# A change to a kernel

A Trainium2 kernel in raw Bass. Each change is traced through the code before it is run; then its result is given, and at the end why.

## The inputs

The reference program's inputs, by name, type and shape:

~~~text
L0_attn_x: float32 [16, 256, 128]
L0_attn_qkv_w: float32 [128, 384]
L0_attn_qkv_b: float32 [384]
L0_attn_out_w: float32 [128, 128]
L0_attn_out_b: float32 [128]
L0_attn_g_attn: float32 [128]
L0_attn_b_attn: float32 [128]
L0_attn_g1: float32 [128]
L0_attn_b1: float32 [128]
L0_attn_g2: float32 [128]
L0_attn_b2: float32 [128]
L0_attn_w_ctx: float32 [128, 128]
L0_attn_w_x: float32 [128, 128]
L0_attn_b_inl: float32 [128]
L0_attn_ff_w1: float32 [128, 512]
L0_attn_ff_b1: float32 [512]
L0_attn_ff_w2: float32 [512, 128]
L0_attn_ff_b2: float32 [128]
L0_ffn_up: float32 [8, 256, 128]
L0_ffn_gate: float32 [8, 256, 128]
L0_ffn_down: float32 [8, 128, 256]
L0_ffn_router: float32 [8, 128]
L0_ffn_w_up_s: float32 [256, 128]
L0_ffn_w_gate_s: float32 [256, 128]
L0_ffn_w_down_s: float32 [128, 256]
L0_c: float32 [16, 128]
L0_wmod: float32 [128, 768]
L1_attn_Wp: float32 [128, 40]
L1_attn_bp: float32 [40]
L1_attn_Wv: float32 [128, 128]
L1_attn_Wo: float32 [128, 128]
L1_ffn_router_w: float32 [128, 8]
L1_ffn_up_w: float32 [7, 128, 512]
L1_ffn_gate_w: float32 [7, 128, 512]
L1_ffn_down_w: float32 [7, 512, 128]
L1_ffn_shared_up_w: float32 [128, 512]
L1_ffn_shared_gate_w: float32 [128, 512]
L1_ffn_shared_down_w: float32 [512, 128]
L1_c: float32 [16, 128]
L1_wmod: float32 [128, 768]
~~~

## The kernel

This version passes the check below. Parts that the changes do not touch are left out, as marked.

~~~python
import concourse.bass as bass
from concourse import mybir
from contextlib import ExitStack
FP32 = mybir.dt.float32
BF16 = mybir.dt.bfloat16
ALU = mybir.AluOpType
ACT = mybir.ActivationFunctionType
AX_X = mybir.AxisListType.X
P = 128
BATCH, SEQ, D = 16, 256, 128
TOK = BATCH * SEQ
CH = 512
NCH = TOK // CH
BPC = CH // SEQ
# ... lines 15 to 18 left out
STEPS, DT = 8, 0.1
EPS = 1e-5
E0, HID0 = 8, 256
E1, HID1, R1 = 7, 512, 8
ALPHA = 2.0
TILES = TOK // P
SLOTS = TILES + 7
SLOTS_AT = (SLOTS, SLOTS - 1)
ROW = D + 2
TURNED = D + 8
RING, OUTS = 12, 8
SQ = P // 32
def adaln_kernel(nc, a):
    ctx = ExitStack()
    with ctx:
        def sb(name, shape, dt=FP32):
            return ctx.enter_context(nc.sbuf_tensor(name, shape, dt))
        def sem(name):
            return ctx.enter_context(nc.semaphore(name))
        X = sb("X", [P, TOK])
        H = sb("H", [P, TILES * TURNED])
        N = sb("N", [P, TOK])
        ATT = sb("ATT", [P, TOK])
        XS = sb("XS", [P, TOK])
        V = N
        ident = sb("ident", [P, P])
# ... lines 45 to 50 stand in the diff
        qmask = sb("qmask", [P, 4])
        prefix = sb("prefix", [P, P])
        before = sb("before", [P, P])
        ones = sb("ones", [P, P])
        rank = sb("rank", [P, 8])
        upto = sb("upto", [P, 8, 8])
        tile_starts = sb("tile_starts", [P, 40])
        tile_ids = sb("tile_ids", [P, 40])
        beforeb = sb("beforeb", [P, P], BF16)
        onesb = sb("onesb", [P, P], BF16)
        keep = sb("keep", [P, 8, TILES])
        token_ids = sb("token_ids", [P, TILES], mybir.dt.int32)
        wqkv = sb("wqkv", [P, 3 * D])
        wout = sb("wout", [P, 2, D])
        wctx = sb("wctx", [P, D])
        wx = sb("wx", [P, D])
        wxs = sb("wxs", [P, D])
        w1 = sb("w1", [P, FF])
        w2 = sb("w2", [P, FF // P, D])
        cols = sb("cols", [P, 16])
        b1c = sb("b1c", [P, FF // P])
        vb = sb("vb", [P, 2, D])
        cT = sb("cT", [P, 2, BATCH])
        sc = sb("sc", [P, 2, BATCH])
        wmod = sb("wmod", [P, 2, 6 * D])
        mod = sb("mod", [P, 2, 6, BATCH])
        gsg = sb("gsg", [P, 4, BATCH])
        gab = sb("gab", [P, 4, BATCH])
        g1s = sb("g1s", [P, 2])
        wpv = sb("wpv", [P, HEADS1 * DEPTH + D])
        bp = sb("bp", [P, 2, HEADS1 * DEPTH])
        wo1 = sb("wo1", [P, 2, D])
        region = sb("region", [P, 2 * (E0 + 1) * HID0])
        VAW = 2 * HEADS0 * 32 + 32
        va1 = region[:, 0:8 * HEADS1 * 32].rearrange("p (a n h c) -> p a n h c", a=4, n=2, c=32)
        up0 = region[:, 0:(E0 + 1) * HID0].rearrange("p (e h) -> p e h", e=E0 + 1)
        gate0 = region[:, (E0 + 1) * HID0:].rearrange("p (e h) -> p e h", e=E0 + 1)
        down0 = sb("down0", [P, E0 + 1, HID0 // P, D])
        up1 = H[:, 0:(E1 + 1) * HID1].rearrange("p (e h) -> p e h", e=E1 + 1)
        gate1 = ATT[:, 0:(E1 + 1) * HID1].rearrange("p (e h) -> p e h", e=E1 + 1)
        down1 = XS[:, 0:(E1 + 1) * HID1].rearrange("p (e j d) -> p e j d", e=E1 + 1, d=D)
        turnw = sb("turnw", [P, 2, TURNED])
        sqb = sb("sqb", [P, 4, CH])
        rsb = sb("rsb", [P, 4, CH])
        xnb = sb("xnb", [P, 4, CH])
        qm = sb("qm", [P, 3, 4, SEQ])
        kf = sb("kf", [P, 3, SEQ])
        selb = sb("selb", [P, 4, P], BF16)
        mxs = sb("mxs", [P, 2, 2, 4, 4, HD0])
        high = mxs[:, :, :, :, :, :].rearrange("p c n j g s -> p (c n j g s)").bitcast(BF16)
        high = high.rearrange("p (c n k h) -> p c n k h", c=2, n=2, h=2)[:, :, :, :, 1]
        mrow = sb("mrow", [P, 2, 3 * P], BF16)
        pr = sb("pr", [P, 6 * P])
        qs = sb("qs", [P, 2, SEQ])
        av = [sqb[:, (b + 1) % 2, :] for b in range(BATCH)]
        rec, ao = rsb[:, 0, :], xnb[:, 0, :]
        lf, lw = qm[:, :, 0:2, :], qm[:, :, 2:4, :]
        av1, rec1, ao1 = sqb[:, 0:2, :], rsb[:, 0:2, :], xnb[:, 0, :]
        pw = sb("pw", [P, 2, 4, 3 * P])
        wgate, wup = [pw[:, :, :, :].rearrange("p w u t -> p (w u t)")[:, 2 * FF * n:2 * FF * (n + 1)]
                      .rearrange("p (b h) -> p b h", b=2) for n in range(2)]
        zb = sb("zb", [P, 2 * HEADS1 * DEPTH])
        ez = sb("ez", [P, 2 * HEADS1 * DEPTH])
        pq = sb("pq", [P, 2 * HEADS1, DEPTH, 2])
        levels = [None, None] + [sb(f"level{d}", [P, 2 * HEADS1, 2 ** d]) for d in range(2, DEPTH + 1)]
        def table(x, n):
            return x[:, n * 256:(n + 1) * 256].rearrange("p (t e) -> p t e", e=8)
        qm_flat = qm[:, :, :, :].rearrange("p a g t -> p (a g t)")
        pr_flat = pr[:, :]
        less, expl, cand, runs = [table(qm_flat, n) for n in range(4)]
        runs = runs.rearrange("p t e -> p (t e)").rearrange("p (e t) -> p e t", e=8)
        onehot = qm_flat[:, 1024:1152].bitcast(BF16).rearrange("p (t e) -> p t e", e=8)
        steps8 = pr_flat[:, 0:320]
        place = table(pr_flat, 2)
        small = sb("small", [P, 8, 40])
        pos = sb("pos", [P, TILES], mybir.dt.int32)
        eid = sb("eid", [P, 40], mybir.dt.int32)
        padded = sb("padded", [P, 16], mybir.dt.int32)
        slot_in = sb("slot_in", [P, RING, ROW])
        slot_out = xnb[:, 2:4, :].rearrange("p a (b d) -> p (a b) d", d=D)
        rows = [x[:, 0:TILES * TURNED].rearrange("p (t c) -> p t c", c=TURNED) for x in (H, region)]
        sorted_rows = [nc.dram_tensor(f"sorted_rows{l}", (SLOTS * P, ROW), FP32) for l in range(2)]
        token_rows = [nc.dram_tensor(f"token_rows{l}", (TOK + SLOTS * P, D), FP32) for l in range(2)]
        PS = ctx.enter_context(nc.psum_tensor("PS", [P, 8, CH], FP32))
# ... lines 135 to 141 left out
        ln_cen, ln_sq, ln_var, ln_lv, ln_rs, ln_xn, ln_out = [sem("ln_" + n) for n in ("cen", "sq", "var", "lv", "rs", "xn", "out")]
        a_qkps, a_k, a_q, a_vps, a_va = [sem("a_" + n) for n in ("qkps", "k", "q", "vps", "va")]
        a_s, a_mx, a_st, a_sp, a_mt, a_m = [sem("a_" + n) for n in ("s", "mx", "st", "sp", "mt", "m")]
        a_t, a_p, a_cut, a_av, a_cp, a_sh = [sem("a_" + n) for n in ("t", "p", "cut", "av", "cp", "sh")]
        a_moved = [sem(f"a_moved{n}") for n in range(2)]
        a_inv, a_on, a_pj, a_att, a_h = [sem("a_" + n) for n in ("inv", "on", "pj", "att", "h")]
        i_p, i_u, i_d, i_v, i_x, i_h, i_w = [sem("i_" + n) for n in ("p", "u", "d", "v", "x", "h", "w")]
        f_h, f_g, f_y, f_hy, f_x = [sem("f_" + n) for n in ("h", "g", "y", "hy", "x")]
        b_zv, b_z, b_va, b_ez, b_lv, b_lt, b_lf, b_w, b_lw, b_st = [
            sem("b_" + n) for n in ("zv", "z", "va", "ez", "lv", "logits", "lf", "w", "lw", "st")]
        b_s, b_p, b_cut, b_av, b_cp, b_sh, b_inv, b_on, b_pj, b_x = [
            sem("b_" + n) for n in ("s", "p", "cut", "av", "cp", "sh", "inv", "on", "pj", "x")]
        RS = [{n: sem(f"r{l}_{n}") for n in (
            "xt", "s_gate", "onehot", "counts", "step", "pos",
            "dispatched", "s_up", "s_silu", "s_hidden", "s_sum", "s_x",
            "back", "x")} for l in range(2)]
        slot_sems = {n: sem("r_" + n) for n in ("xt_even", "xt_odd", "eid", "xk", "xf", "gate", "up", "wgate", "wup", "silu", "hidden", "down", "y")}
        r_load, r_sent = [sem(f"r_load{n}") for n in range(RING)], [sem(f"r_sent{n}") for n in range(RING)]
        for l in range(2):
            RS[l].update(slot_sems, load=r_load, sent=r_sent)
        chunk_in = [sem(f"chunk_in{n}") for n in range(NCH)]
        r_fill, r_fix = sem("r_fill"), sem("r_fix")
        st_out = sem("st_out")
        va_ones, wo_zero = sem("va_ones"), sem("wo_zero")
# ... lines 166 to 172 stand in the diff
        TURNS = [range(3 * h, min(3 * h + 3, TILES)) for h in range(-(-TILES // 3))]
        TAKEN = [len(TURNS[n::2]) for n in range(2)]
        A_PST, A_PSO, A_PSM = 3, 6, 7
        A_UNITS = 8 * BATCH
        A_LAG = 11
        A_CUT = 160
        A_STEPS = 8 * (BATCH + 2)
        F_H, F_Y = 6, 7
        def u_bank(q):
            return 4 + (q % 4 if q < 4 * STEPS else q % 2)
        NORM_STEPS = {8 * (b + 3) + (5 if b < BATCH - 3 else 2) if b < BATCH - 2 else 8 * (b + 2) + 6: b for b in range(BATCH)}
        OUT_STEPS = {8 * (b + 3) + 7 if b < BATCH - 3 else 8 * (b + 3) + 3 if b < BATCH - 2 else 8 * (b + 2) + 7: b
                     for b in range(BATCH)}
        SPREAD_BY_DMA = BATCH - 2
        SPREAD_STEPS = {8 * (b + 2) + 5: b for b in range(SPREAD_BY_DMA, BATCH)}
        LOG_STEPS = {8 * (b + 3) if b < BATCH - 2 else 8 * (b + 2) + 5: b for b in range(BATCH)}
        EXP_STEPS = {8 * (b + 3) + (2 if b < BATCH - 3 else 0) if b < BATCH - 2 else 8 * (b + 2) + 5: b for b in range(BATCH)}
        RESIDUAL_STEPS = {8 * (b + 4) + 2 if b < BATCH - 3 else 8 * (b + 3) + (5 if b < BATCH - 2 else 1): b
                          for b in range(BATCH - 1)}
        B_PSO, B_PSX = 6, 7
        ZV = HEADS1 * DEPTH + D
        LN_EXP = "natural_log_exp_and_others"
        LN_MODA0, LN_ATTN, LN_G1, LN_G2, LN_MODB0, LN_MODA1, LN_MODB1 = range(7)
# ... lines 196 to 198 left out
        MOE = [dict(l=0, E=E0, NH=HID0 // P, HID=HID0, up=up0, gate=gate0, down=down0, cap=E0 - 1, ln=LN_MODB0),
               dict(l=1, E=E1, NH=HID1 // P, HID=HID1, up=up1, gate=gate1, down=down1, cap=E1 - 1, ln=LN_MODB1)]
# ... lines 201 to 206 left out
        def _(sp):
            def tokens(k):
                s = slice(k * CH, (k + 1) * CH)
                sp.dma_start(X[:, s], a["xT"][:, s]).then_inc(chunk_in[k], 16)
            sp.dma_start(center[:, :], a["center"]).then_inc(ld_s, 16)
# ... lines 212 to 220 left out
            for dst, src in ((wqkv, a["wqkv"]), (vb, a["vb"]), (qmask, a["qmask"]),
                             (ident, a["ident"]), (identb, a["identb"]), (maskqk, a["maskqk"]),
                             (maskkq, a["maskkq"])):
                sp.dma_start(dst[...], src).then_inc(ld_a, 16)
# ... lines 225 to 228 left out
            for dst, src in ((wctx, a["wctx"]), (wx, a["wx"]), (w1, a["w1"]), (w2, a["w2"]), (b1c, a["b1c"])):
                sp.dma_start(dst[...], src).then_inc(ld_b, 16)
            for dst, src in ((down0, a["down0"]), (turnw[:, 0, 0:D], a["ident"]), (turnw[:, 0, D:], a["rw0"]),
                             (rank, a["rank"]), (before, a["before"]), (ones, a["ones"]), (upto, a["upto"]),
                             (tile_starts, a["tile_starts"]), (tile_ids, a["tile_ids"]), (token_ids, a["token_ids"])):
                sp.dma_start(dst[...], src).then_inc(ld_m0, 16)
            for dst, src in ((wpv[:, 0:HEADS1 * DEPTH], a["wp"]), (wpv[:, HEADS1 * DEPTH:], a["wv1"]), (bp[:, :, :], a["bp"]),
                             (prefix[:, :], a["prefix"])):
                sp.dma_start(dst, src).then_inc(ld_l1, 16)
# ... lines 238 to 253 left out
            for dst, src in ((up0, a["up0"]), (gate0, a["gate0"])):
                sp.dma_start(dst, src).then_inc(ld_m0, 16)
            sp.wait_ge(i_h, NCH)
            for dst, src in ((gate1, a["gate1"]), (down1, a["down1"])):
                sp.dma_start(dst, src).then_inc(ld_m1, 16)
# ... lines 259 to 264 left out
                        sp.wait_ge(q["xk"], l * SLOTS + k - RING + 1)
                        sp.wait_ge(q["y"], l * SLOTS + k - RING + 1)
                        sp.wait_ge(q["sent"][r], of_slot(l, k - RING))
                    sp.dma_start(slot_in[:, r, :], sorted_rows[l][k * P:(k + 1) * P, :]).then_inc(q["load"][r], 16)
            def returned(l):
                q = RS[l]
                sp.wait_ge(q["s_x"], NCH - 1)
                for r in range(RING):
                    sp.wait_ge(q["sent"][r], 16 * sum(n[r] for n in LOADS_AT[:l + 1]))
                for n in range(NCH):
                    if n == NCH - 1:
                        sp.wait_ge(q["s_up"], NCH * MOE[l]["NH"])
                    sp.dma_start(N[:, n * CH:(n + 1) * CH].rearrange("p (n d) -> p n d", d=D),
                                 token_rows[l][n * CH:(n + 1) * CH, :].rearrange("(n p) d -> p n d", p=P)
                                 ).then_inc(chunk_in[n], 16)
            tiles(0)
            sp.dma_start(up1, a["up1"]).then_inc(ld_m1, 16)
            returned(0)
            tiles(1)
            returned(1)
            for t in range(NCH):
                sp.wait_ge(RS[1]["x"], t + 1)
                sp.dma_start(a["out"][:, t * CH:(t + 1) * CH], X[:, t * CH:(t + 1) * CH]).then_inc(st_out, 16)
# ... lines 288 to 300 stand in the diff
                    t = 8 * call + k
                    pe.wait_ge(ln_sq, t + 1)
                    pe.wait_ge(ln_lv, t + 3 - len(at[1]))
                    nc.tensor.matmul(PS[:, at[1][k % len(at[1])], :], meanm[:, :], sqb[:, k % 4, :],
                                     start=True, stop=True).then_inc(ln_var, 1)
                    if k + 2 < last:
                        centre(k + 2)
                    if between:
                        between(k)
            def modulation(l):
                pe.wait_ge(ld_c[l], 32)
                pe.wait_ge(mod_silu, 4)
                for m in range(6):
                    c = (l * 6 + m) * BATCH
                    last = nc.tensor.matmul(PS[:, 7, c:c + BATCH], wmod[:, l, m * D:(m + 1) * D], sc[:, l, :],
                                            start=True, stop=True)
                last.then_inc(mod_ps, 1)
            pe.wait_ge(ld_s, 32)
            pe.wait_ge(credit, 2)
            ln(LN_MODA0, X, lambda k: pe.wait_ge(chunk_in[k], 16),
               lambda k: modulation(0) if k == 0 else modulation(1) if k == 6 else None)
            def idle(n, bank, width=CH):
                for _ in range(n):
                    nc.tensor.matmul(PS[:, bank, 0:width], center[:, :], wmod[:, 0, 0:width], start=True, stop=True)
# ... lines 325 to 335 left out
            ln(LN_ATTN, H, lambda k: pe.wait_ge(ln_out, LNO + k + 1), first_batch)
            def project_v(b):
                if b >= 4:
                    pe.wait_ge(a_att, 2 * (b - 3))
                elif b:
# ... lines 341 to 347 left out
            def out_columns(first, last):
                for c in range(2):
                    m = nc.tensor.matmul(PS[:, A_PSM, SEQ + first:SEQ + last], wout[:, c, :], ao[:, c * SEQ + first:c * SEQ + last],
# ... lines 351 to 363 left out
            def out_project(b):
# ... lines 365 to 367 left out
                elif b == BATCH - 4:
# ... lines 369 to 372 left out
            def row_scores(t, n, low):
# ... lines 374 to 379 left out
                else:
                    if t < 2:
                        pe.wait_ge(ln_xn, 8 * LN_ATTN + 10 + t)
# ... lines 383 to 385 left out
            def minus_maxima(v):
                b, g, pair = v // 8, v % 8 // 2, (2 * (v % 2), 2 * (v % 2) + 1)
                if v == 0:
                    pe.wait_ge(mod_step, 11)
                    pe.wait_ge(ln_xn, 8 * LN_ATTN + 12)
# ... lines 391 to 454 left out
                    project_v(b)
                if u == 5 and b + 1 < BATCH:
                    project_qk(b + 1)
                if t in OUT_STEPS:
                    out_project(OUT_STEPS[t])
            idle(1, 0)
            pe.wait_ge(a_h, BATCH)
            ln(LN_G1, H)
            pe.wait_ge(ld_b, 80)
            pe.wait_ge(i_w, 1)
            def pull(q):
                half, n, k = q // (4 * STEPS), q // 4 % STEPS, q % 4
                s = slice((4 * half + k) * CH, (4 * half + k + 1) * CH)
                if n == 0:
                    if half:
                        pe.wait_ge(i_u, q - 3)
                    else:
                        pe.wait_ge(ln_out, LNO + 8 * LN_G1 + k + 1)
                        pe.wait_ge(ln_xn, 8 * LN_G1 + k + 9)
                    nc.tensor.matmul(PS[:, k, :], wctx[:, :], ATT[:, s], start=True, stop=False)
                    nc.tensor.matmul(PS[:, k, :], wxs[:, :], XS[:, s], start=False, stop=True).then_inc(i_p, 1)
                else:
# ... lines 477 to 485 stand in the diff
                    pe.wait_ge(ln_out, LNO + 8 * LN_G2 + t + 1)
                if j:
                    pe.wait_ge(f_g, j + 4)
                else:
                    pe.wait_ge(ln_xn, 8 * LN_G2 + 8)
                nc.tensor.matmul(PS[:, F_H, :], w1[:, j % 4 * P:(j % 4 + 1) * P], N[:, t * CH:(t + 1) * CH],
                                 start=True, stop=True).then_inc(f_h, 1)
            def narrow(j):
                if j % 4 == 0:
                    pe.wait_ge(f_hy, j // 4 + 2)
                pe.wait_ge(f_g, j + 5)
                m = nc.tensor.matmul(PS[:, F_Y, :], w2[:, j % 4, :], sqb[:, j % 4, :], start=(j % 4 == 0), stop=(j % 4 == 3),
                                     skip_group_check=True)
# ... lines 499 to 509 stand in the diff
                pe.wait_ge(ln_out, LNO + 8 * LN_G2 + t + 1)
                for j in range(FF // P):
                    if t == NCH // 2:
                        pe.wait_ge(ln_xn, 8 * LN_G2 + 9 + j)
                    pe.wait_ge(f_g, 4 * t + j + 1)
                    nc.tensor.matmul(PS[:, j, :], w1[:, j * P:(j + 1) * P], N[:, t * CH:(t + 1) * CH],
                                     start=True, stop=True).then_inc(f_h, 1)
                pe.wait_ge(f_hy, t + 1)
                for j in range(FF // P):
                    pe.wait_ge(f_g, 4 * t + j + 5)
                    last = nc.tensor.matmul(PS[:, 4 + t % 2, :], w2[:, j, :], sqb[:, j, :],
                                            start=(j == 0), stop=(j == FF // P - 1))
                last.then_inc(f_y, 1)
            def moe(c):
                E, NH, HID, l = c["E"], c["NH"], c["HID"], c["l"]
                up, gate, down, q = c["up"], c["gate"], c["down"], RS[c["l"]]
                down_f = (down[:, :, :, :] if l == 0 else down).rearrange("p e j d -> p (e j d)")
                def route(k):
                    pe.wait_ge(ln_out, LNO + 8 * c["ln"] + k + 1)
                    for h in turned_by(k):
                        if h >= 3:
                            pe.wait_ge(q["xt_even" if h % 2 else "xt_odd"], l * TAKEN[(h - 3) % 2] + (h - 3) // 2 + 1)
# ... lines 532 to 535 left out
                ln(c["ln"], X, c["ready_pe"], lambda k: route(k - 3) if k >= 3 else None, at=LN_AT3)
                for k in range(NCH - 3, NCH):
                    route(k)
                def shared_in(j):
                    x = N[:, j // NH * CH:(j // NH + 1) * CH]
# ... lines 541 to 624 left out
            def turn_back(l, k):
# ... lines 626 to 629 left out
                for n in range(4):
                    m = nc.tensor.transpose(PS[:, 6 + k % 2, n * P:(n + 1) * P], N[:, k * CH + n * P:k * CH + (n + 1) * P],
# ... lines 632 to 644 left out
            ln(LN_MODA1, X, residual_ready)
            pe.wait_ge(ld_l1, LD_L1)
            pe.wait_ge(va_ones, 7)
            def project_zv(b):
# ... lines 649 to 653 left out
                for n in range(2):
                    last = nc.tensor.matmul(PS[:, 4, n * ZV:(n + 1) * ZV], N[:, b * SEQ + n * P:b * SEQ + (n + 1) * P], wpv[:, :],
                                            start=True, stop=True)
                last.then_inc(b_zv, 1)
            def transpose_leaves(b):
# ... lines 659 to 661 left out
                for g in range(2):
                    for n in range(2):
                        h = n * HEADS1 + 4 * g
                        last = nc.tensor.transpose(PS[:, 5, g * SEQ + n * P:g * SEQ + (n + 1) * P],
                                                   levels[DEPTH][:, h:h + 4, :].rearrange("p h l -> p (h l)"), ident[:, :])
                last.then_inc(b_lt, 1)
# ... lines 668 to 686 left out
            def weigh_wave(b, g):
# ... lines 688 to 694 left out
                for k in range(2):
                    for u in range(4):
                        last = nc.tensor.matmul(PS[32 * u:32 * u + 32, B_PSO, c + P * k:c + SEQ],
# ... lines 698 to 700 left out
                last.then_inc(b_av, 1)
            def out_project1(b):
# ... lines 703 to 705 left out
                for g in range(2):
                    last = nc.tensor.matmul(PS[:, B_PSX, 0:SEQ], wo1[:, g, :], ao1[:, g * SEQ:(g + 1) * SEQ],
                                            start=(g == 0), stop=(g == 1))
                last.then_inc(b_pj, 1)
# ... lines 710 to 739 left out
        def _(act):
# ... lines 741 to 748 left out
            def ln(call, between=None, at=LN_AT, late=False, first=0, last=NCH, ahead=None):
                def square(k):
                    act.wait_ge(ln_cen, 8 * call + k + 1)
                    nc.scalar.activation(sqb[:, k % 4, :], PS[:, at[0][k % len(at[0])], :], ACT.Square).then_inc(ln_sq, 1)
                square(first)
                square(first + 1)
                if ahead:
                    ahead()
                for k in range(first, last):
                    t = 8 * call + k
                    act.wait_ge(ln_var, t + 1)
                    nc.scalar.activation(rsb[:, k % 4, :], PS[:, at[1][k % len(at[1])], :], ACT.Ln, bias=EPS).then_inc(ln_lv, 1)
                    if k + 2 < last and not late:
                        square(k + 2)
                    act.wait_ge(ln_lv, t + 3)
                    nc.scalar.activation(rsb[:, k % 4, :], rsb[:, k % 4, :], ACT.Exp, scale=-0.5).then_inc(ln_rs, 1)
                    if k + 2 < last and late:
                        square(k + 2)
                    if between:
                        between(k)
            nc.scalar.preload_act_table_set(LN_EXP)
            ln(LN_MODA0, ahead=exp_c)
# ... lines 771 to 778 left out
            ln(LN_ATTN, lambda k: take_qk(0) if k == 5 else None)
# ... lines 780 to 809 left out
            def add_bias(b, first, last):
                return nc.scalar.activation(ATT[:, b * SEQ + first:b * SEQ + last], PS[:, A_PSM, SEQ + first:SEQ + last],
# ... lines 812 to 814 left out
                if 0 <= v < A_UNITS:
                    exps(v)
                if u == 1 and 1 <= b <= BATCH:
                    copy_maxima(b - 1)
                if t in LOG_STEPS:
                    log_sums(LOG_STEPS[t])
                if t in EXP_STEPS:
                    exp_sums(EXP_STEPS[t])
                if u == 4 and b >= 2:
                    keep_weighed(b - 2)
                if u == 5 and b + 1 < BATCH:
                    take_qk(b + 1)
                if t in OUT_STEPS:
                    act.wait_ge(a_pj, OUT_STEPS[t] + 1)
                    if OUT_STEPS[t] < BATCH - 3:
                        add_bias(OUT_STEPS[t], 0, A_CUT).then_inc(a_att, 1)
                    else:
                        add_bias(OUT_STEPS[t], 0, SEQ).then_inc(a_att, 2)
            ln(LN_G1)
            def bend(q):
                act.wait_ge(i_p, q + 1)
                if 4 <= q < 4 * STEPS:
                    act.wait_ge(i_v, q - 3)
# ... lines 838 to 844 stand in the diff
                if j % 4 == 0:
                    act.wait_ge(f_y, j // 4 + 1)
                nc.scalar.activation(sqb[:, j % 4, :], PS[:, bank, :], ACT.Gelu, bias=b1c[:, j % 4:j % 4 + 1]).then_inc(f_g, 1)
            for q in range(4 * STEPS):
                bend(q)
            nc.scalar.preload_act_table_set(LN_EXP)
            ln(LN_G2, at=LN_AT_U, last=NCH // 2)
            nc.scalar.preload_act_table_set("gelu_and_others")
            for j in range(2 * STEPS):
                bend(4 * STEPS + 2 * j)
                gelu(j, F_H)
                bend(4 * STEPS + 2 * j + 1)
            nc.scalar.preload_act_table_set(LN_EXP)
            act.wait_ge(f_y, NCH // 2 + 1)
            ln(LN_G2, first=NCH // 2)
            for j in range(2 * NCH, 4 * NCH):
                gelu(j, j % 4)
            def moe(c):
                NH, HID, l, q = c["NH"], c["HID"], c["l"], RS[c["l"]]
                def keep_rows(k):
                    for h in turned_by(k):
                        if h % 2:
                            act.wait_ge(q["xt"], h + 1)
# ... lines 868 to 871 left out
                ln(c["ln"], lambda k: keep_rows(k - 4) if k >= 4 else None, at=LN_AT3, late=True)
# ... lines 873 to 919 left out
            ln(LN_MODA1, late=True)
# ... lines 921 to 960 left out
        def _(dve):
            nc.vector.sem_inc(ln_xn, 4)
# ... lines 963 to 968 left out
            def silu_c():
# ... lines 970 to 975 left out
                nc.vector.tensor_tensor(sc[:, :, :], sc[:, :, :], cT[:, :, :], ALU.mult).then_inc(mod_silu, 1)
            def modulate(l):
# ... lines 978 to 982 left out
                for n, m in ((0, 2), (1, 5)):
                    nc.vector.tensor_scalar(gsg[:, 2 * l + n, :], mod[:, l, m, :], 0.0, 2.0, ALU.is_ge, ALU.mult)
                    nc.vector.scalar_tensor_tensor(out=gab[:, 2 * l + n, :], in0=mod[:, l, m, :], scalar=-1.0,
                                                   in1=mod[:, l, m, :], op0=ALU.mult, op1=ALU.max)
                for m in (1, 4):
                    last = nc.vector.tensor_scalar(mod[:, l, m, :], mod[:, l, m, :], 1.0, None, ALU.add)
                last.then_inc(mod_step, 1)
# ... lines 990 to 994 left out
                nc.vector.tensor_tensor(gab[:, g, :], gsg[:, g, :], gab[:, g, :], ALU.mult).then_inc(mod_step, 1)
                dve.wait_ge(mod_step, steps + 4)
            def ln(call, dst, scale, shift, ahead=None, between=None, at=LN_AT, first=0, last=NCH, settle=True):
                def settle_chunk(k):
                    dve.wait_ge(ln_xn, 8 * call + k + 5)
                    if scale.shape[1] == 1:
                        m = nc.vector.tensor_scalar(dst[:, k * CH:(k + 1) * CH], xnb[:, k % 4, :], scale, shift,
                                                    ALU.mult, ALU.add)
                    else:
                        for b in range(BPC):
                            n = k * BPC + b
                            m = nc.vector.tensor_scalar(dst[:, n * SEQ:(n + 1) * SEQ], xnb[:, k % 4, b * SEQ:(b + 1) * SEQ],
                                                        scale[:, n:n + 1], shift[:, n:n + 1], ALU.mult, ALU.add)
                    m.then_inc(ln_out, 1)
                for k in range(first, last):
                    t = 8 * call + k
                    if ahead:
                        ahead(k)
                    dve.wait_ge(ln_rs, t + 1)
                    dve.wait_ge(ln_out, t + 1)
                    nc.vector.tensor_tensor(xnb[:, k % 4, :], PS[:, at[0][k % len(at[0])], :], rsb[:, k % 4, :],
                                            ALU.mult).then_inc(ln_xn, 1)
                    if k > first and settle:
                        settle_chunk(k - 1)
                    if between:
                        between(k)
                if settle:
                    settle_chunk(last - 1)
            silu_c()
            ln(LN_MODA0, H, mod[:, 0, 1, :], mod[:, 0, 0, :], ahead=lambda k: modulate(0) if k == 1 else None)
# ... lines 1025 to 1028 left out
            nc.vector.tensor_scalar(selb[:, :, :], qmask[:, :].rearrange("p (g o) -> p g o", o=1).to_broadcast([P, 4, P]),
                                    0.0, -1.0, ALU.is_gt, ALU.mult).then_inc(mod_step, 1)
            ln(LN_ATTN, N, col(C_GA), col(C_BA))
            def maxima(t):
# ... lines 1033 to 1035 left out
                for n in range(2):
# ... lines 1037 to 1040 left out
                    nc.vector.tensor_tensor_reduce(x[:, 0:SEQ], x[:, 0:SEQ], above[:, :], 1.0, -3e38, ALU.add, ALU.max,
                                                   mxs[:, t // 8 % 2, 1, j, g, 0:1])
                    nc.vector.tensor_tensor_reduce(x[:, SEQ:SEQ + P], x[:, SEQ:SEQ + P], above[:, P:SEQ], 1.0, -3e38,
                                                   ALU.add, ALU.max, mxs[:, t // 8 % 2, 0, j, g, 0:1]).then_inc(a_mx, 1)
            def upper(b, s):
                return high[:, b % 2, :, :].rearrange("p n (j g s) -> p n j g s", j=4, s=HD0)[:, :, :, :, s]
            def split_maxima(b):
                dve.wait_ge(a_mx, 16 * b + 16)
                nc.vector.tensor_tensor(mxs[:, b % 2, :, :, :, 1], mxs[:, b % 2, :, :, :, 0], upper(b, 0),
                                        ALU.subtract).then_inc(a_st, 1)
            def last_part(b):
                dve.wait_ge(a_st, b + 1)
                nc.vector.tensor_tensor(mxs[:, b % 2, :, :, :, 2], mxs[:, b % 2, :, :, :, 1], upper(b, 1),
# ... lines 1054 to 1067 left out
            def normalise(b):
                dve.wait_ge(a_inv, 2 * b + 2)
                if 1 <= b < BATCH - 2:
                    dve.wait_ge(a_mt, b + 3)
                elif b:
                    dve.wait_ge(a_pj, b)
                nc.vector.tensor_tensor(ao[:, :], av[b], rec[:, :], ALU.mult).then_inc(a_on, 1)
            dve.wait_ge(va_ones, 6)
            dve.wait_ge(mod_step, 10)
            for t in range(A_STEPS):
                b, u = t // 8, t % 8
                if t in SPREAD_STEPS:
                    spread_sums(SPREAD_STEPS[t])
                if u == 4 and b < BATCH:
                    values(b)
                if t < A_UNITS:
                    maxima(t)
                if t == A_UNITS:
                    last_part(BATCH - 1)
                if t in NORM_STEPS:
                    normalise(NORM_STEPS[t])
                if u == 7 and b < BATCH:
                    split_maxima(b)
# ... lines 1091 to 1096 stand in the diff
                return q // (4 * STEPS), q // 4 % STEPS, q % 4
            def drive(q):
                half, n, k = step_of(q)
                s = slice((4 * half + k) * CH, (4 * half + k + 1) * CH)
                dve.wait_ge(i_u, q + 1)
                if n:
                    dve.wait_ge(i_x, q - 3)
                m = nc.vector.scalar_tensor_tensor(out=PS[:, u_bank(q), :] if n else V[:, s], in0=XS[:, s], scalar=-DT * DT,
                                                   in1=PS[:, u_bank(q), :], op0=ALU.mult, op1=ALU.add)
                m.then_inc(i_d if n else i_v, 1)
            def velocity(q):
                half, n, k = step_of(q)
                s = slice((4 * half + k) * CH, (4 * half + k + 1) * CH)
                if n:
                    dve.wait_ge(i_d, half * 4 * (STEPS - 1) + 4 * (n - 1) + k + 1)
                    nc.vector.scalar_tensor_tensor(out=V[:, s], in0=V[:, s], scalar=1.0 - DT, in1=PS[:, u_bank(q), :],
                                                   op0=ALU.mult, op1=ALU.add).then_inc(i_v, 1)
            def settle(c):
                s = slice(c * CH, (c + 1) * CH)
                dve.wait_ge(i_x, c // 4 * 4 * STEPS + 4 * (STEPS - 1) + c % 4 + 1)
                nc.vector.scalar_tensor_tensor(out=H[:, s], in0=XS[:, s], scalar=DT * DT, in1=H[:, s],
                                               op0=ALU.mult, op1=ALU.add).then_inc(i_h, 1)
            def feed(t, bank):
                s = slice(t * CH, (t + 1) * CH)
                dve.wait_ge(f_y, t + 2)
                nc.vector.scalar_tensor_tensor(out=H[:, s], in0=PS[:, bank, :], scalar=col(C_FB2), in1=H[:, s],
                                               op0=ALU.add, op1=ALU.add).then_inc(f_hy, 1)
                dve.wait_ge(f_hy, t + 3)
                for n in range(t * BPC, (t + 1) * BPC):
                    s = slice(n * SEQ, (n + 1) * SEQ)
                    last = nc.vector.scalar_tensor_tensor(out=X[:, s], in0=H[:, s], scalar=gab[:, 0, n:n + 1], in1=X[:, s],
                                                          op0=ALU.mult, op1=ALU.add)
                last.then_inc(f_x, 1)
            for q in range(4 * STEPS):
# ... lines 1131 to 1139 stand in the diff
                if q > 4 * STEPS:
                    velocity(q - 1)
# ... lines 1142 to 1147 stand in the diff
            velocity(STEPS * NCH - 1)
            for c in range(NCH // 2 + 2, NCH):
                settle(c)
            feed(NCH // 2 - 1, F_Y)
            ln(LN_G2, N, col(C_G2), col(C_B2), first=NCH // 2)
            for t in range(NCH // 2, NCH):
                feed(t, 4 + t % 2)
            def gated(l, n, ps):
                return nc.vector.scalar_tensor_tensor(out=X[:, n * SEQ:(n + 1) * SEQ], in0=ps,
                                                      scalar=gab[:, 2 * l + 1, n:n + 1], in1=X[:, n * SEQ:(n + 1) * SEQ],
                                                      op0=ALU.mult, op1=ALU.add)
            def moe(c):
                E, NH, HID, l, q = c["E"], c["NH"], c["HID"], c["l"], RS[c["l"]]
                def keep_rows(k):
                    for h in turned_by(k):
                        if h % 2 == 0:
                            dve.wait_ge(q["xt"], h + 1)
                            t, n = TURNS[h][0], len(TURNS[h])
                            nc.vector.tensor_copy(rows[l][:, t:t + n, :],
                                                  PS[:, XT[h % 3], 0:n * TURNED].rearrange("p (n d) -> p n d", d=TURNED)
                                                  ).then_inc(q["xt_even"], 1)
                ln(c["ln"], N, mod[:, l, 4, :], mod[:, l, 3, :],
                   between=lambda k: keep_rows(k - 4) if k >= 4 else None, at=LN_AT3)
# ... lines 1171 to 1176 left out
                def shared_next(n):
                    for j in range(todo[0], min(todo[0] + n, NCH * NH)):
                        dve.wait_ge(q["s_silu"], j + 3)
                        dve.wait_ge(q["s_up"], j + 1)
                        nc.vector.tensor_tensor(rsb[:, j % 2, :], sqb[:, j % 2, :], PS[:, 2 + j % 2, :],
                                                ALU.mult).then_inc(q["s_hidden"], 1)
# ... lines 1183 to 1204 left out
                link(nc.vector.scalar_tensor_tensor(out=cand, in0=less, scalar=0.0,
                                                    in1=over(rank[:, :].rearrange("p (o e) -> p o e", o=1), T8),
                                                    op0=ALU.is_equal, op1=ALU.mult))
# ... lines 1208 to 1210 left out
                if l:
# ... lines 1212 to 1214 left out
                    link(nc.vector.tensor_scalar(weight, onehot[:, :, 7], -ALPHA, ALPHA, ALU.mult, ALU.add))
                    link(nc.vector.tensor_tensor(rows[l][:, :, D + 1], weight, invert, ALU.mult))
# ... lines 1217 to 1225 left out
                link(nc.vector.tensor_tensor_scan(runs_flat, keep[:, :, :].rearrange("p e t -> p (e t)"), PS[:, 7, 0:256], 0.0, ALU.mult, ALU.add))
# ... lines 1227 to 1231 left out
                link(nc.vector.tensor_tensor_scan(ends, keep[:, 0, 1:9], starts, 0.0, ALU.mult, ALU.add))
# ... lines 1233 to 1237 left out
                link(nc.vector.tensor_tensor(place, place, onehot, ALU.mult))
# ... lines 1239 to 1246 left out
                nc.vector.tensor_scalar(eid[:, :], small[:, 0, :], float(c["cap"]), float(HID), ALU.min,
                                        ALU.mult).then_inc(q["eid"], 1)
# ... lines 1249 to 1251 left out
                def gate_hidden(k):
# ... lines 1253 to 1257 left out
                    nc.vector.tensor_tensor(rsb[:, b, 0:HID], sqb[:, b, 0:HID], PS[:, 2 + b, 0:HID],
                                            ALU.mult).then_inc(q["hidden"], 1)
# ... lines 1260 to 1299 left out
            ln(LN_MODA1, N, mod[:, 1, 1, :], mod[:, 1, 0, :], settle=False,
# ... lines 1301 to 1310 left out
            def leaves(b):
# ... lines 1312 to 1318 left out
                nc.vector.tensor_scalar(pq[:, :, :, 1:2], pq[:, :, :, 0:1], -1.0, 1.0, ALU.mult, ALU.add).then_inc(b_st, 1)
                for d in range(2, DEPTH + 1):
# ... lines 1321 to 1324 left out
                    last = nc.vector.tensor_tensor(levels[d][:, :, :].rearrange("p h (m o) -> p h m o", o=2),
                                                   up.to_broadcast([P, 2 * HEADS1, m, 2]),
                                                   step.to_broadcast([P, 2 * HEADS1, m, 2]), ALU.mult)
                    last.then_inc(b_lv if d == DEPTH else b_st, 1)
# ... lines 1329 to 1336 left out
            def normalise1(b):
# ... lines 1338 to 1340 left out
                nc.vector.tensor_tensor(ao1[:, :], av1[:, b % 2, :], rec1[:, b % 2, :], ALU.mult).then_inc(b_on, 1)
            def residual1(b):
                dve.wait_ge(b_pj, b + 1)
                s = slice(b * SEQ, (b + 1) * SEQ)
                nc.vector.scalar_tensor_tensor(out=X[:, s], in0=PS[:, B_PSX, 0:SEQ], scalar=gab[:, 2, b:b + 1],
                                               in1=X[:, s], op0=ALU.mult, op1=ALU.add).then_inc(b_x, 1)
# ... lines 1347 to 1376 left out
        def _(pool):
# ... lines 1378 to 1385 left out
            def mask_queries(b, g):
# ... lines 1387 to 1389 left out
                nc.gpsimd.tensor_scalar(qm[:, b % 3, g, :], qs[:, b % 2, :], qmask[:, g:g + 1], None, ALU.mult).then_inc(a_q, 1)
            def residual(b):
                pool.wait_ge(a_att, 2 * (b + 1))
                s = slice(b * SEQ, (b + 1) * SEQ)
                nc.gpsimd.tensor_tensor(H[:, s], H[:, s], ATT[:, s], ALU.add).then_inc(a_h, 1)
# ... lines 1395 to 1405 left out
            nc.gpsimd.memset(mxs[:, :, :, :, :, :].rearrange("p c n j g s -> p (c n j g s)"), 0.0).then_inc(va_ones, 1)
# ... lines 1407 to 1425 left out
            for q in range(STEPS * NCH):
                c = 4 * (q // (4 * STEPS)) + q % 4
                s = slice(c * CH, (c + 1) * CH)
                pool.wait_ge(i_v, q + 1)
                nc.gpsimd.tensor_tensor(XS[:, s], XS[:, s], V[:, s], ALU.add).then_inc(i_x, 1)
# ... lines 1431 to 1450 left out
            for n in range(BATCH):
                pool.wait_ge(ln_xn, 8 * LN_MODA1 + n // BPC + 5)
                m = nc.gpsimd.tensor_scalar(N[:, n * SEQ:(n + 1) * SEQ], xnb[:, n // BPC % 4, n % BPC * SEQ:(n % BPC + 1) * SEQ],
                                            mod[:, 1, 1, n:n + 1], mod[:, 1, 0, n:n + 1], ALU.mult, ALU.add)
# ... lines 1455 to 1459 left out
def kernel(**inputs):
# ... lines 1461 to 1475 left out
    arr["center"] = (np.eye(D) - 1.0 / D).astype(f)
# ... lines 1477 to 1530 left out
~~~

## The check

Each version is built for the chip and then run in the instruction-level simulator with its race detector on. The run must end, and the outputs must be finite and agree with the reference within bounds. A version can fail by a data race, a semaphore race, a deadlock, NaN or inf, wrong values, a read of memory that it has not written, or a refusal by the build. The simulator fills memory that was never written with NaN and refuses most reads of bytes that still belong to an earlier tile. The race detector takes semaphore waits and drains, with what follows from them, as order. Queue order serves between TensorE's matmuls and transposes, except in the row-tile case below; on another engine it does not order a compute instruction's write after an earlier compute instruction's read, whatever the distance. It also counts as data races, when nothing orders them, two engines on one PSUM bank and 32-partition quadrant, reads included; two matmuls from different row tiles of one tiling mode into one bank and quadrant; and two Pool instructions in which different Q7 cores both read or both write the same 16 partitions, the cores being counted from each operand's start partition. A wait on an engine's compute instruction covers its earlier compute instructions. Most reads of SBUF or PSUM bytes last written under another tensor's name are refused, padding included.

## Change 1, to the kernel above

~~~diff
--- before.py
+++ after.py
@@ -45,6 +45,7 @@
         identb = sb("identb", [P, P], BF16)
         center = sb("center", [P, P])
         meanm = sb("meanm", [P, P])
+        center_u = sb("center_u", [P, P])
         maskqk = sb("maskqk", [P, P], BF16)
         above = sb("above", [P, SEQ])
         maskkq = sb("maskkq", [P, P], BF16)
@@ -166,7 +167,8 @@
         block = ctx.enter_context(nc.Block())
         LN_AT = (0, 1, 2, 3), (4, 5)
         LN_AT3 = (0, 1, 2), (4, 5)
-        LN_AT_U = (6, 7, 4), (5,)
+        LN_AT_U = (4, 5, 6, 2), (7, 3)
+        JOINED = 3
         LATE_AT = (2, 3)
         AHEAD = 4
         XT = (3, 6, 7)
@@ -288,13 +290,18 @@
             sp.wait_ge(st_out, 16 * NCH)
         @block.tensor
         def _(pe):
-            def ln(call, src, ready=None, between=None, at=LN_AT, first=0, last=NCH):
+            def ln(call, src, ready=None, between=None, at=LN_AT, first=0, last=NCH, joined=0):
                 def centre(k):
                     if ready:
                         ready(k)
                     pe.wait_ge(ln_xn, 8 * call + k + 5 - len(at[0]))
-                    nc.tensor.matmul(PS[:, at[0][k % len(at[0])], :], center[:, :], src[:, k * CH:(k + 1) * CH],
-                                     start=True, stop=True).then_inc(ln_cen, 1)
+                    m = nc.tensor.matmul(PS[:, at[0][k % len(at[0])], :], center[:, :], src[:, k * CH:(k + 1) * CH],
+                                         start=True, stop=(k >= joined))
+                    if k < joined:
+                        pe.wait_ge(i_x, 4 * (STEPS - 1) + k + 1)
+                        m = nc.tensor.matmul(PS[:, at[0][k % len(at[0])], :], center_u[:, :], XS[:, k * CH:(k + 1) * CH],
+                                             start=False, stop=True)
+                    m.then_inc(ln_cen, 1)
                 centre(first)
                 centre(first + 1)
                 for k in range(first, last):
@@ -477,9 +484,15 @@
                     pe.wait_ge(i_v, q - 3)
                     nc.tensor.matmul(PS[:, k, :], wxs[:, :], V[:, s], start=False, stop=True,
                                      skip_group_check=True).then_inc(i_p, 1)
-            for q in range(4 * STEPS + 4):
+            for q in range(4 * STEPS):
                 pull(q)
-            ln(LN_G2, H, lambda k: pe.wait_ge(i_h, k + 1), at=LN_AT_U, last=NCH // 2)
+            def state_done(k):
+                if k < JOINED:
+                    pe.wait_ge(i_v, 4 * (STEPS - 1) + k + 1)
+                else:
+                    pe.wait_ge(i_h, 1)
+            pe.wait_ge(i_w, 3)
+            ln(LN_G2, H, state_done, at=LN_AT_U, last=NCH // 2, joined=JOINED)
             def widen(j):
                 t = j // 4
                 if j % 4 == 0:
@@ -499,11 +512,9 @@
                 if j % 4 == 3:
                     m.then_inc(f_y, 1)
             for j in range(2 * STEPS):
-                if j >= 2:
-                    pull(4 * STEPS + 2 * j)
+                pull(4 * STEPS + 2 * j)
                 widen(j)
-                if j >= 2:
-                    pull(4 * STEPS + 2 * j + 1)
+                pull(4 * STEPS + 2 * j + 1)
                 narrow(j)
             ln(LN_G2, H, lambda k: pe.wait_ge(i_h, k + 1), first=NCH // 2)
             for t in range(NCH // 2, NCH):
@@ -838,7 +849,7 @@
                 elif q >= 4 * STEPS + 2:
                     act.wait_ge(i_v, q - 1)
                 elif q == 4 * STEPS:
-                    act.wait_ge(ln_xn, 8 * LN_G2 + 7)
+                    act.wait_ge(ln_xn, 8 * LN_G2 + 6)
                 nc.scalar.activation(PS[:, u_bank(q), :], PS[:, q % 4, :], ACT.Tanh, bias=col(C_INL)).then_inc(i_u, 1)
             def gelu(j, bank):
                 act.wait_ge(f_h, j + 1)
@@ -1091,6 +1102,7 @@
             dve.wait_ge(ld_b, 80)
             nc.vector.tensor_scalar(wxs[:, :], wx[:, :], DT * DT, None, ALU.mult).then_inc(i_w, 1)
             nc.vector.tensor_scalar(g1s[:, :], cols[:, C_G1:C_B1 + 1], 1.0 / (DT * DT), None, ALU.mult).then_inc(i_w, 1)
+            nc.vector.tensor_scalar(center_u[:, :], center[:, :], DT * DT, None, ALU.mult).then_inc(i_w, 1)
             dve.wait_ge(i_w, 2)
             ln(LN_G1, XS, g1s[:, 0:1], g1s[:, 1:2])
             def step_of(q):
@@ -1131,9 +1143,8 @@
                 drive(q)
                 if q:
                     velocity(q - 1)
-            settle(0)
             velocity(4 * STEPS - 1)
-            for c in range(1, NCH // 2):
+            for c in range(JOINED, NCH // 2):
                 settle(c)
             ln(LN_G2, N, col(C_G2), col(C_B2), at=LN_AT_U, last=NCH // 2)
             for q in range(4 * STEPS, STEPS * NCH):
@@ -1142,6 +1153,8 @@
                 if q == STEPS * NCH - 1:
                     settle(NCH // 2)
                 drive(q)
+                if q < 4 * STEPS + JOINED:
+                    settle(q - 4 * STEPS)
                 if q % 8 == 0 and q >= 4 * STEPS + 8:
                     feed(q // 8 - STEPS // 2 - 1, F_Y)
             settle(NCH // 2 + 1)
~~~

### Trace

1. The diff, hunk by hunk.
- A new SBUF tensor `center_u` [P, P] fp32, 512 bytes per partition.
- `LN_AT_U` goes from `(6, 7, 4), (5,)` to `(4, 5, 6, 2), (7, 3)`; `JOINED = 3` is new.
- PE `ln` gains `joined`: for k < 3 a second matmul, `center_u` by `XS`, accumulates into the same bank after a wait on `i_x`.
- The first pull loop shrinks from 4*STEPS+4 = 36 to 32. `state_done` waits `i_v` for k < 3 and `i_h >= 1` for k = 3; `i_w >= 3` is added.
- The j loop now pulls for every j.
- ACT waits `ln_xn >= 8*LN_G2+6` at q == 32 instead of +7.
- DVE writes `center_u`, with an `i_w` increment.
- DVE settles only c = 3 before the norm; `settle(0..2)` move after `drive(32..34)`.

2. Constants. CH = 512, NCH = 8, STEPS = 8, 4*STEPS = 32, LN_G2 = 3. `LN_AT_U` serves k = 0..3: centre banks 4, 5, 6, 2; variance banks 7, 3, 7, 3. `nc.vector.sem_inc(ln_xn, 4)` gives `ln_xn` an offset of 4, so chunk k of call c has finished xn at 8c+k+5.

3. Centre waits. `ln_xn >= 8*call + k + 5 - 4` = 25+k for k = 0..3. At k = 0 the 25 is below LN_G1's final 16+7+5 = 28, and k = 3 needs 28, also LN_G1. Other users of the banks must therefore be closed by other waits. Variance waits: `ln_lv >= t+3-2` = t+1, where `ln_lv` seems offset (ACT waits t+3 after its own Ln of chunk k, so offset 2). At k = 0 this means Ln up to the previous call; at k = 2 it covers Ln of chunk 0 on bank 7. That closes variance reuse.

4. Banks 4..7 hold u during half 0: `u_bank(q) = 4 + q%4`. The last users are q = 28..31: ACT tanh writes bank 4+k, `drive(28+k)` reads it and writes it (n = 7), and `velocity(28+k)` reads it, incrementing `i_v`. Does the centre of k = 0 overwrite bank 4 early? `state_done(0)` waits `i_v >= 28+1` = 29. `i_v` increments: q = 0..3 in drive (4), then velocity one each, so `i_v` = 29 is `velocity(28)`. Bank 4 is released. k = 1 waits 30 (bank 5), k = 2 waits 31 (bank 6). All closed.

5. Bank 7, variance k = 0. Its last user is `velocity(31)`, `i_v` = 32. The PE order is centre(0), centre(1), then for k = 0 the waits `ln_sq`, `ln_lv`, then the variance matmul on bank 7. Does anything order `velocity(31)` before it? The visible chain is centre(1), which waits `i_v >= 30` and `i_x >= 4*7+1+1` = 30. `ln_sq >= t+1`: ACT squares chunk 0 after `ln_cen`. ACT's tanh of q = 31 precedes on ACT, giving bank 7 written, but `drive(31)` and `velocity(31)` on DVE still read it.

6. DVE order near the end: q = 31: `drive(31)`, `velocity(30)`; then `velocity(31)`. With `i_v >= 30` = `velocity(29)`, which is issued after `drive(30)`. So at `centre(1)` only `velocity(29)` is known complete. The join needs `i_x >= 30`, Pool's add of q = 29. The variance matmul k = 0 then waits `ln_sq >= 25`: ACT's square of chunk 0. Are there further waits between? `square(first)` and `square(first+1)` wait only `ln_cen`; `ln_sq >= 25` might be met after `square(0)`. The `ln_sq` counter has no shown offset: chunk 0 is its 25th. So is anything tying it to `velocity(31)`? ACT's own queue runs bend(31) first, which waits `i_p >= 32` and `i_v >= 28`. `pull(31)` waits `i_v >= 28` (q-3).

7. `drive(31)` waits `i_u >= 32`, then reads and writes bank 7 on DVE; `velocity(31)` reads it again after `i_d`. The PE matmul on bank 7 with start=True waits for neither. Does the centre at k = 2 come before it? In the loop body the order is variance matmul, then `if k + 2 < last: centre(k + 2)`. So centre(2), with its `i_v >= 31`, is issued after the bank 7 write, and even 31 is `velocity(30)`, not 31. The first wait on PE that covers `velocity(31)` is `i_h >= 1` at k = 3. The question is whether `i_h` gives it earlier: no, `settle(3)` comes after `velocity(31)`.

8. Left-out lines might add waits in ACT's `square`, but that body is printed in full and has only `ln_cen`. The `centre` and the variance loop on PE are printed. Could `preload_act_table_set` carry order to DVE? It is on ACT and waits for nothing on DVE. Could `ln_xn` cover it? The wait values 25 and 26 belong to LN_G1. So bank 7 is open unless the earlier version had the same hazard. In the old code, centre banks were 6, 7, 4 with `i_h >= k+1`; `settle(0)` came after `drive(31)`, `velocity(30)`, and centre(1) on bank 7 waited `i_h >= 2`, after `velocity(31)`. The old code did close it.

9. How near in time is it? After `velocity(29)` DVE still has `drive(31)`, `velocity(30)`, `velocity(31)`. PE meanwhile needs Pool's add of q = 29 and two fp32 matmuls plus ACT's square. Does a detector based on ordering need the overlap in time? The check counts accesses that nothing orders, so timing does not excuse it. Yet the order should be rechecked for indirect links: Pool's add q = 29 waits `i_v >= 30`. DVE at q = 31: `drive(31)` waits `i_x >= 28`. None points from `velocity(31)` to PE.

10. Bank 3, variance k = 1: tanh of q = 31 read PS bank 3 on ACT; `ln_sq` is a later ACT increment and covers it. Bank 2, centre k = 3: tanh of q = 30 likewise, and `i_h >= 1` follows. Both closed.

11. The second half: `pull(32)` writes bank 0, free; `pull(34)` writes bank 2 and needs xn of chunk 3 (`ln_xn` 32). `widen` at j = 0 waits `ln_xn >= 8*3+8` = 32 before `pull(33)`, `pull(34)`. Bank 3 (q = 35) needs Ln of chunk 3, which precedes that xn. ACT's `bend(32)` writes `u_bank(32)` = 4 with `ln_xn >= 30`, chunk 1's xn, enough for bank 4 (chunk 0); `bend(33)` writes bank 5, chunk 1. Closed.

12. `center_u`: DVE increments `i_w` to 3, PE waits 3, and 512 bytes is small growth. Its value DT*DT matches `settle`, H + DT*DT*XS. `settle(0..2)` write H after the centre matmuls, behind `drive(32)`, whose `i_u >= 33` follows `ln_xn`. `i_h` order: first settle is 3, so `i_h >= 1` means chunk 3; `feed(0)` comes at q = 40, after settles. Sound.

13. Weighing: values and liveness hold up, and no cycle appears, since every `i_v`, `i_x` and `i_h` value is reached without the norm. The remaining fault is the k = 0 variance matmul into bank 7, with no wait reaching `drive(31)` or `velocity(31)` on DVE. It does not depend on hidden lines in the paths followed. The forecast is a data race in PSUM bank 7.

Verdict before the run: it fails with a data race (chance of passing: 10 in 100).

### Result

The version was refused by the build.

~~~text
AssertionError: ran out of SBUF while allocating tensor slot_in (dt.float32[128, 12, 130]); need 6240B, have 5728B (base=223616, top=229344)
  line 1541, in kernel: adaln_kernel(nc, args)
  line 130, in adaln_kernel: slot_in = sb("slot_in", [P, RING, ROW])
  line 35, in sb: return ctx.enter_context(nc.sbuf_tensor(name, shape, dt))
~~~

## Trying a fix

The build stops at `slot_in`: 12 * 130 * 4 = 6240 bytes are needed and 229344 - 223616 = 5728 remain. The gap is 512, exactly the P * 4 bytes that the new `center_u` takes; step 12 called that growth small. The matrix must share dead bytes. `wout` serves layer 0's attention only, and its first half has the right shape. Its new contents must be written after the last output projection; behind `ln(LN_G1)` on DVE, the `ln_rs` waits cover PE's attention work. Behind this refusal stands the race of steps 5 to 7: `velocity(31)` still reads bank 7 when the first variance matmul writes it. Banks 2 and 3 are released by ACT's squares, and bank 7 can serve centre chunk 3, which waits for `i_h`.

~~~diff
--- before.py
+++ after.py
@@ -46,5 +46,4 @@
         center = sb("center", [P, P])
         meanm = sb("meanm", [P, P])
-        center_u = sb("center_u", [P, P])
         maskqk = sb("maskqk", [P, P], BF16)
         above = sb("above", [P, SEQ])
@@ -64,4 +63,5 @@
         wqkv = sb("wqkv", [P, 3 * D])
         wout = sb("wout", [P, 2, D])
+        center_u = wout[:, 0, :]
         wctx = sb("wctx", [P, D])
         wx = sb("wx", [P, D])
@@ -168,5 +168,5 @@
         LN_AT = (0, 1, 2, 3), (4, 5)
         LN_AT3 = (0, 1, 2), (4, 5)
-        LN_AT_U = (4, 5, 6, 2), (7, 3)
+        LN_AT_U = (4, 5, 6, 7), (2, 3)
         JOINED = 3
         LATE_AT = (2, 3)
@@ -1103,7 +1103,7 @@
             nc.vector.tensor_scalar(wxs[:, :], wx[:, :], DT * DT, None, ALU.mult).then_inc(i_w, 1)
             nc.vector.tensor_scalar(g1s[:, :], cols[:, C_G1:C_B1 + 1], 1.0 / (DT * DT), None, ALU.mult).then_inc(i_w, 1)
-            nc.vector.tensor_scalar(center_u[:, :], center[:, :], DT * DT, None, ALU.mult).then_inc(i_w, 1)
             dve.wait_ge(i_w, 2)
             ln(LN_G1, XS, g1s[:, 0:1], g1s[:, 1:2])
+            nc.vector.tensor_scalar(center_u[:, :], center[:, :], DT * DT, None, ALU.mult).then_inc(i_w, 1)
             def step_of(q):
                 return q // (4 * STEPS), q // 4 % STEPS, q % 4
~~~

The allocation total returns to the passing kernel's. PE's `i_w` wait for 3 is still met before DVE's first `drive`, so no cycle arises. Chunk 3's centre in bank 7 follows `settle(3)`, hence `velocity(31)`; `widen(0)` waits for its xn before `narrow(0)` reuses the bank and before `pull(34)` takes bank 2. The risks are a left-out later use of `wout` and a left-out wait on one of the counts that changed order. Chance of passing: 80 in 100.

The patched version passed the check.

The run confirms that sharing `wout` frees enough room and that the new order passes; the patched version was not run on a chip. The patch cures the shortage; it drops the separate tensor and the change's bank choice, but keeps the joined centre matmuls, the later settles and the restored pulls. That `wout` serves "layer 0's attention only" rests partly on left-out lines, as the forecast admits. The bank hunk was not tested alone, so the bank 7 race stays traced, not shown. A wait for `i_v` at 32 before `centre(1)` would also close it.

## Why change 1 failed

The rule is the allocator's limit: every SBUF tensor must fit in what the earlier ones leave in a partition. The message reports it at `slot_in`, and the Trainium skill's SBUF page agrees in size: 224 KiB active per partition, about 208 KiB usable after the descriptor scratch. Before the change the fit was exact: `slot_in` filled the remaining space to the last byte.

On a chip. The build refuses this version, so no program exists and nothing reaches a chip.

The trace in hindsight. Step 12 went wrong: "512 bytes is small growth". It assumed free room without a sum over the allocations, and there was none. Step 13 repeated the miss by weighing only values, cycles and races, and so it and the verdict forecast a data race where the build refused the kernel.

Steps 5 to 9 traced a second fault, the k = 0 variance matmul into bank 7. The printed waits support it, but no run shows it: the build stopped the first run, and the patched version, which passed, no longer has it.

To carry over. When a change adds an SBUF tensor to a kernel whose tensors nearly fill the 208 KiB per partition, add up all allocations in bytes before tracing order, however small the new one is.
